# A change to a kernel

A Trainium2 kernel in Tile. Each change is traced through the code before it is run; then its result is given, and at the end why.

## The inputs

From the reference program:

~~~python
kernel_name = 'mk_seq_postln_d2_jaxref_r4_1926a8'
~~~

The reference program's inputs, by name, type and shape:

~~~text
L0_attn_x: float32 [4, 1024, 256]
L0_attn_conv_weight: float32 [256, 1, 4]
L0_attn_conv_bias: float32 [256]
L0_attn_Wr_w: float32 [256, 256]
L0_attn_Wr_b: float32 [256]
L0_attn_Wi_w: float32 [256, 256]
L0_attn_Wi_b: float32 [256]
L0_attn_log_a: float32 [256]
L0_attn_out_w: float32 [256, 256]
L0_attn_norm_w: float32 [256]
L0_ffn_W1: float32 [256, 1024]
L0_ffn_b1: float32 [1024]
L0_ffn_W2: float32 [1024, 256]
L0_ffn_b2: float32 [256]
L1_attn_in_proj_w: float32 [512, 256]
L1_attn_conv_w: float32 [256, 1, 4]
L1_attn_conv_b: float32 [256]
L1_attn_x_proj_w: float32 [33, 256]
L1_attn_dt_proj_w: float32 [256, 1]
L1_attn_dt_proj_b: float32 [256]
L1_attn_A_log: float32 [256, 16]
L1_attn_out_proj_w: float32 [256, 256]
L1_ffn_w1: float32 [256, 1024]
L1_ffn_b1: float32 [1024]
L1_ffn_w2: float32 [1024, 256]
L1_ffn_b2: float32 [256]
~~~

## The kernel

This version passes the check below.

~~~python
from contextlib import ExitStack
import concourse.bass as bass
import concourse.tile as tile
from concourse import mybir
from concourse.masks import make_identity
from concourse._compat import with_exitstack
F32 = mybir.dt.float32
F32R = mybir.dt.float32r
AF = mybir.ActivationFunctionType
ALU = mybir.AluOpType
P = 128
D = 256
T = 512
NS = 4
INTER = 1024
NI = INTER // P
NST = 16
LE_SET = "natural_log_exp_and_others"
@with_exitstack
def kernel_body(
    ctx: ExitStack,
    tc: tile.TileContext,
    x: bass.AP,
    conv0_w: bass.AP,
    conv0_b: bass.AP,
    wrT: bass.AP,
    wr_b: bass.AP,
    wiT: bass.AP,
    wi_b: bass.AP,
    log_a: bass.AP,
    out_wT: bass.AP,
    norm_w: bass.AP,
    f0_w1: bass.AP,
    f0_b1: bass.AP,
    f0_w2: bass.AP,
    f0_b2: bass.AP,
    in_projT: bass.AP,
    conv1_w: bass.AP,
    conv1_b: bass.AP,
    x_projT: bass.AP,
    dt_w: bass.AP,
    dt_b: bass.AP,
    a_log: bass.AP,
    out_projT: bass.AP,
    f1_w1: bass.AP,
    f1_b1: bass.AP,
    f1_w2: bass.AP,
    f1_b2: bass.AP,
    out: bass.AP,
):
    nc = tc.nc
    NB, L, _ = x.shape
    NHALF = L // T
    NBLK = NB * NHALF
    cp = ctx.enter_context(tc.tile_pool(name="const", bufs=1))
    wk = ctx.enter_context(tc.tile_pool(name="work", bufs=2))
    ps = ctx.enter_context(tc.tile_pool(name="psum", bufs=2, space=bass.MemoryType.PSUM))
    dr = ctx.enter_context(tc.tile_pool(name="dram", bufs=2, space=bass.MemoryType.DRAM))
    V, S, G, TE = nc.vector, nc.scalar, nc.gpsimd, nc.tensor
    def ctile(shape, name, dt=F32):
        return cp.tile(shape, dt, tag=name, name=name)
    uid = [0]
    def wtile(shape, tag, bufs, dt=F32):
        uid[0] += 1
        return wk.tile(shape, dt, tag=tag, name=f"{tag}_{uid[0]}", bufs=bufs)
    def ptile(shape, tag="mm", bufs=4):
        uid[0] += 1
        return ps.tile(shape, F32, tag=tag, name=f"{tag}_{uid[0]}", bufs=bufs)
    ident = ctile([P, P], "ident")
    make_identity(nc, ident)
    mhalf = ctile([P, NS], "mhalf")
    G.memset(mhalf, -0.5)
    lnhalf = ctile([P, 1], "lnhalf")
    G.memset(lnhalf, -0.6931471805599453)
    tiny = ctile([P, 1], "tiny")
    G.memset(tiny, 1e-18)
    def load_vec(src, name, n=2):
        t = ctile([P, n], name)
        nc.sync.dma_start(t, src.rearrange("(c p) -> p c", p=P))
        return t
    def load_mat(src, name, eng=None):
        k, m = src.shape
        t = ctile([P, k // P, m], name)
        (eng or nc.sync).dma_start(t, src.rearrange("(c p) m -> p c m", p=P))
        return t
    c0w = ctile([P, 2, 4], "c0w")
    nc.sync.dma_start(c0w, conv0_w.rearrange("(c p) k -> p c k", p=P))
    c0b = load_vec(conv0_b, "c0b")
    la = load_vec(log_a, "la")
    rb = load_vec(wr_b, "rb")
    ib = load_vec(wi_b, "ib")
    wr_sb = load_mat(wrT, "wr_sb")
    wi_sb = load_mat(wiT, "wi_sb")
    ow_sb = load_mat(out_wT, "ow_sb")
    nw = ctile([P, D], "nw")
    nc.sync.dma_start(nw, norm_w.partition_broadcast(P))
    V.tensor_scalar(rb, rb, 0.5, None, op0=ALU.mult)
    V.tensor_scalar(ib, ib, 0.5, None, op0=ALU.mult)
    sp = ctile([P, 2], "sp")
    sp2 = ctile([P, 2], "sp2")
    sp3 = ctile([P, 2], "sp3")
    rate = ctile([P, 2], "rate")
    rate_h = ctile([P, 2], "rate_h")
    clip_r = ctile([P, 2], "clip_r")
    clip_s = ctile([P, 2], "clip_s")
    S.activation(sp, la, AF.Abs)
    S.activation(sp, sp, AF.Exp, scale=-1.0)
    S.preload_act_table_set(LE_SET)
    S.activation(sp2, sp, AF.Ln, bias=1.0)
    V.tensor_scalar(sp3, sp, 1.0, -1.0, op0=ALU.add, op1=ALU.add)
    V.tensor_tensor(sp3, sp, sp3, ALU.subtract)
    V.tensor_tensor(sp2, sp2, sp3, ALU.add)
    V.tensor_scalar(sp3, la, -1.0, 0.0, op0=ALU.mult, op1=ALU.max)
    V.tensor_tensor(sp2, sp2, sp3, ALU.add)
    near = ctile([P, 2], "near")
    V.tensor_scalar(near, sp, 1.0, None, op0=ALU.add)
    V.reciprocal(sp, near)
    V.tensor_scalar(sp, sp, -1.0, 1.0, op0=ALU.mult, op1=ALU.add)
    V.tensor_scalar(sp3, sp, 0.25, 1.0 / 3.0, op0=ALU.mult, op1=ALU.add)
    V.tensor_tensor(sp3, sp3, sp, ALU.mult)
    V.scalar_tensor_tensor(sp3, sp3, 0.5, sp, op0=ALU.add, op1=ALU.mult)
    V.scalar_tensor_tensor(sp3, sp3, 1.0, sp, op0=ALU.add, op1=ALU.mult)
    V.tensor_tensor(sp3, sp3, sp2, ALU.subtract)
    V.tensor_scalar(near, la, 4.0, None, op0=ALU.is_gt)
    V.tensor_tensor(sp3, sp3, near, ALU.mult)
    V.tensor_tensor(sp2, sp2, sp3, ALU.add)
    V.tensor_scalar(rate, sp2, -8.0, -1e-30, op0=ALU.mult, op1=ALU.min)
    V.tensor_scalar(rate_h, rate, 0.5, None, op0=ALU.mult)
    V.tensor_scalar(sp3, rate, -1.0, None, op0=ALU.mult)
    V.reciprocal(sp2, sp3)
    V.tensor_scalar(clip_r, sp2, 32.23619130191664, None, op0=ALU.mult)
    V.tensor_scalar(clip_s, sp2, 160.0, None, op0=ALU.mult)
    def split(src, name, tag):
        k, m = src.shape
        kc = k // P
        hi = ctile([P, kc, m], name + "h", F32R)
        lo = ctile([P, kc, m], name + "l", F32R)
        for c in range(kc):
            st = wtile([P, NI, T], "hid", 1)
            st = st.rearrange("p a b -> p (a b)")[:, :m]
            nc.sync.dma_start(st, src[c * P : (c + 1) * P, :])
            G.tensor_copy(hi[:, c, :], st)
            V.tensor_tensor(lo[:, c, :], st, hi[:, c, :].bitcast(F32), ALU.subtract)
        return hi, lo
    def bias_rows(src, name):
        st = ctile([1, D], name + "s")
        nc.sync.dma_start(st, src.rearrange("(o d) -> o d", o=1))
        return st
    W1 = [None, None]
    W2 = [None, None]
    B1 = [None, None]
    B2 = [None, None]
    def load_ffn(i, w1, b1, w2, b2):
        W1[i] = split(w1, f"w1_{i}", "st")
        B1[i] = load_vec(b1, f"b1_{i}", NI)
        W2[i] = load_mat(w2, f"w2_{i}")
        t = ctile([P, D], f"b2_{i}")
        nc.sync.dma_start(t, b2.partition_broadcast(P))
        B2[i] = t
    load_ffn(0, f0_w1, f0_b1, f0_w2, f0_b2)
    ip_hi, ip_lo = split(in_projT, "ip", "st")
    c1w = ctile([P, 2, 4], "c1w")
    nc.sync.dma_start(c1w, conv1_w.rearrange("(c p) k -> p c k", p=P))
    c1b = load_vec(conv1_b, "c1b")
    xp_w = load_mat(x_projT, "xp_w")
    V.tensor_scalar(xp_w, xp_w, 0.5, None, op0=ALU.mult)
    dtw = load_vec(dt_w, "dtw")
    dtb = load_vec(dt_b, "dtb")
    a_sb = ctile([P, 2, NST], "a_sb")
    nc.sync.dma_start(a_sb, a_log.rearrange("(c p) n -> p c n", p=P))
    S.activation(a_sb, a_sb, AF.Exp)
    V.tensor_scalar(a_sb, a_sb, -1.0, None, op0=ALU.mult)
    op_sb = load_mat(out_projT, "op_sb")
    load_ffn(1, f1_w1, f1_b1, f1_w2, f1_b2)
    state = ctile([P, 2, NST], "state")
    carry_h = ctile([P, 2], "carry_h")
    carry_s = ctile([P, 2], "carry_s")
    halo0 = ctile([P, 2, 3], "halo0")
    halo1 = ctile([P, 2, 3], "halo1")
    def layernorm_stats(v, mv, s):
        st = wtile([P, 6], "bnst", 4)
        V.bn_stats(st, v[:, s, :])
        V.bn_aggr(mv[:, s, :], st)
    def layernorm_fin(v, mv, dst):
        nm = wtile([P, NS], "nm", 3)
        rs = wtile([P, NS], "rs", 3)
        G.tensor_scalar(nm, mv[:, :, 0], -1.0, None, op0=ALU.mult)
        G.tensor_scalar(rs, mv[:, :, 1], 1e-5, None, op0=ALU.add)
        G.tensor_tensor(rs, rs, mhalf, ALU.pow)
        for s in range(NS):
            G.tensor_scalar(dst[:, s, :], v[:, s, :], nm[:, s : s + 1], rs[:, s : s + 1],
                            op0=ALU.add, op1=ALU.mult)
    def transpose_split(src):
        hi = wtile([P, 2, T], "th", 1, F32R)
        lo = wtile([P, 2, T], "tl", 1, F32R)
        for c in range(2):
            pt = ptile([P, T])
            for s in range(NS):
                TE.transpose(pt[:, s * P : (s + 1) * P], src[:, s, c * P : (c + 1) * P], ident)
            S.copy(hi[:, c, :], pt)
            V.tensor_tensor(lo[:, c, :], pt, hi[:, c, :].bitcast(F32), ALU.subtract)
            yield
        return hi, lo
    def mm3(dst, lhs, rhs, lsl, rsl, kc=2):
        n = 0
        for a, b in ((0, 0), (0, 1), (1, 0)):
            for c in range(kc):
                TE.matmul(dst, lhs[a][:, c, lsl], rhs[b][:, c, rsl], start=(n == 0), stop=(n == 3 * kc - 1))
                n += 1
    def ffn(i, src):
        xt = yield from transpose_split(src)
        hid = wtile([P, NI, T], "hid", 1)
        for f in range(NI):
            ph = ptile([P, T])
            mm3(ph, W1[i], xt, slice(f * P, (f + 1) * P), slice(0, T))
            S.activation(hid[:, f, :], ph, AF.Relu, bias=B1[i][:, f : f + 1])
            yield
        v = wtile([P, NS, D], "v", 2)
        mv = wtile([P, NS, 2], "mv", 3)
        G.tensor_tensor(v, src, B2[i].rearrange("p (o d) -> p o d", o=1).to_broadcast([P, NS, D]), ALU.add)
        for s2 in range(NS // 2):
            po = ptile([P, 2, D])
            for q in range(2):
                s = 2 * s2 + q
                for f in range(NI):
                    TE.matmul(po[:, q, :], hid[:, f, s * P : (s + 1) * P], W2[i][:, f, :],
                              start=(f == 0), stop=(f == NI - 1))
                yield
            V.tensor_tensor(v[:, 2 * s2 : 2 * s2 + 2, :], po, v[:, 2 * s2 : 2 * s2 + 2, :], ALU.add)
            for q in range(2):
                layernorm_stats(v, mv, 2 * s2 + q)
            yield
        return v, mv
    def stage_a(k):
        b, half = divmod(k, NHALF)
        xn = wtile([P, NS, D], "xn", 1)
        nc.sync.dma_start(xn, x[b, half * T : (half + 1) * T, :].rearrange("(s p) d -> p s d", p=P))
        xcs = []
        for c in range(2):
            pt = ptile([P, T])
            for s in range(NS):
                TE.transpose(pt[:, s * P : (s + 1) * P], xn[:, s, c * P : (c + 1) * P], ident)
            xt = wtile([P, T + 3], f"xt{c}", 1)
            if half == 0:
                G.memset(xt[:, 0:3], 0.0)
            else:
                G.tensor_copy(xt[:, 0:3], halo0[:, c, :])
            S.copy(xt[:, 3 : T + 3], pt)
            if half < NHALF - 1:
                G.tensor_copy(halo0[:, c, :], xt[:, T : T + 3])
            xc = wtile([P, T], f"xc{c}", 1)
            V.tensor_scalar(xc, xt[:, 0:T], c0w[:, c, 0:1], c0b[:, c : c + 1], op0=ALU.mult, op1=ALU.add)
            for t in range(1, 4):
                V.scalar_tensor_tensor(xc, xt[:, t : t + T], c0w[:, c, t : t + 1], xc, op0=ALU.mult, op1=ALU.add)
            xcs.append(xc)
            yield
        rr, ee, tis = [], [], []
        for c in range(2):
            pr = ptile([P, T])
            for ci in range(2):
                TE.matmul(pr, wr_sb[:, ci, c * P : (c + 1) * P], xcs[ci], start=(ci == 0), stop=(ci == 1))
            thr = wtile([P, T], "a_thr", 2)
            S.activation(thr, pr, AF.Tanh, scale=0.5, bias=rb[:, c : c + 1])
            rr.append(thr)
            yield
            pi = ptile([P, T])
            for ci in range(2):
                TE.matmul(pi, wi_sb[:, ci, c * P : (c + 1) * P], xcs[ci], start=(ci == 0), stop=(ci == 1))
            thi = wtile([P, T], "a_thi", 2)
            S.activation(thi, pi, AF.Tanh, scale=0.5, bias=ib[:, c : c + 1])
            tis.append(thi)
            yield
        for c in range(2):
            e = wtile([P, T], "a_e", 2)
            S.activation(e, rr[c], AF.Exp, scale=rate[:, c : c + 1], bias=rate[:, c : c + 1])
            S.activation(e, e, AF.Relu, scale=-1.0, bias=1.0)
            G.tensor_scalar(rr[c], rr[c], 1.0, clip_r[:, c : c + 1], op0=ALU.add, op1=ALU.min)
            V.scalar_tensor_tensor(xcs[c], tis[c], 1.0, xcs[c], op0=ALU.add, op1=ALU.mult)
            ee.append(e)
            yield
        bb = xcs
        S.preload_act_table_set(LE_SET)
        for c in range(2):
            S.activation(ee[c], ee[c], AF.Ln, bias=tiny)
        hs = []
        for c in range(2):
            S.activation(ee[c], ee[c], AF.Exp, scale=0.5, bias=lnhalf)
            V.scalar_tensor_tensor(bb[c], ee[c], 5e-4, bb[c], op0=ALU.max, op1=ALU.mult)
            cum = wtile([P, T + 1], f"cum{c}", 1)
            if half == 0:
                G.memset(cum[:, 0:1], 0.0)
            else:
                G.tensor_copy(cum[:, 0:1], carry_s[:, c : c + 1])
            V.tensor_tensor_scan(cum[:, 1 : T + 1], rr[c], clip_s[:, c : c + 1].to_broadcast([P, T]),
                                 cum[:, 0:1], op0=ALU.add, op1=ALU.min)
            yield
            G.tensor_tensor(rr[c], cum[:, 1 : T + 1], cum[:, 0:T], ALU.subtract)
            S.activation(rr[c], rr[c], AF.Exp, scale=rate_h[:, c : c + 1])
            h = wtile([P, T], f"h{c}", 1)
            V.tensor_tensor_scan(h, rr[c], bb[c],
                                 0.0 if half == 0 else carry_h[:, c : c + 1], op0=ALU.mult, op1=ALU.add)
            if half < NHALF - 1:
                G.tensor_copy(carry_s[:, c : c + 1], cum[:, T : T + 1])
                G.tensor_copy(carry_h[:, c : c + 1], h[:, T - 1 : T])
            hs.append(h)
            yield
        v = wtile([P, NS, D], "v", 2)
        mv = wtile([P, NS, 2], "mv", 3)
        ms = wtile([P, NS], "ms", 2)
        pos = []
        for s2 in range(NS // 2):
            po = ptile([P, 2, D])
            for q in range(2):
                s = 2 * s2 + q
                for c in range(2):
                    TE.matmul(po[:, q, :], hs[c][:, s * P : (s + 1) * P], ow_sb[:, c, :],
                              start=(c == 0), stop=(c == 1))
                S.activation(v[:, s, :], po[:, q, :], AF.Square, accum_out=ms[:, s : s + 1])
            pos.append(po)
            yield
        G.tensor_scalar(ms, ms, 1.0 / D, 1e-6, op0=ALU.mult, op1=ALU.add)
        G.tensor_tensor(ms, ms, mhalf, ALU.pow)
        for s in range(NS):
            V.scalar_tensor_tensor(v[:, s, :], pos[s // 2][:, s % 2, :], ms[:, s : s + 1], nw,
                                   op0=ALU.mult, op1=ALU.mult)
            G.tensor_tensor(v[:, s, :], v[:, s, :], xn[:, s, :], ALU.add)
            layernorm_stats(v, mv, s)
        yield
        y = wtile([P, NS, D], "y1", 1)
        layernorm_fin(v, mv, y)
        yield
        return y
    def stage_b(k, y):
        v, mv = yield from ffn(0, y)
        x2 = wtile([P, NS, D], "x2", 2)
        layernorm_fin(v, mv, x2)
        yield
        return x2
    def stage_c(k, x2):
        b, half = divmod(k, NHALF)
        hi, lo = yield from transpose_split(x2)
        xss = []
        for c in range(2):
            pi = ptile([P, T])
            mm3(pi, (ip_hi, ip_lo), (hi, lo), slice(c * P, (c + 1) * P), slice(0, T))
            xi = wtile([P, T + 3], f"xt{c}", 1)
            if half == 0:
                G.memset(xi[:, 0:3], 0.0)
            else:
                G.tensor_copy(xi[:, 0:3], halo1[:, c, :])
            S.copy(xi[:, 3 : T + 3], pi)
            if half < NHALF - 1:
                G.tensor_copy(halo1[:, c, :], xi[:, T : T + 3])
            xs = wtile([P, T], f"u{c}", 2)
            th = wtile([P, T], "c_t", 2)
            V.tensor_scalar(xs, xi[:, 0:T], c1w[:, c, 0:1], c1b[:, c : c + 1], op0=ALU.mult, op1=ALU.add)
            for t in range(1, 4):
                V.scalar_tensor_tensor(xs, xi[:, t : t + T], c1w[:, c, t : t + 1], xs, op0=ALU.mult, op1=ALU.add)
            S.activation(th, xs, AF.Tanh, scale=0.5)
            V.scalar_tensor_tensor(xs, th, 1.0, xs, op0=ALU.add, op1=ALU.mult)
            xss.append(xs)
            yield
        g2 = wtile([P, NS, D], "g2", 1)
        for s2 in range(NS // 2):
            pz = ptile([P, 2, D])
            for q in range(2):
                s = 2 * s2 + q
                mm3(pz[:, q, :], (hi, lo), (ip_hi, ip_lo), slice(s * P, (s + 1) * P), slice(D, 2 * D))
            zs = g2[:, 2 * s2 : 2 * s2 + 2, :]
            S.activation(zs, pz, AF.Tanh, scale=0.5)
            V.scalar_tensor_tensor(zs, zs, 1.0, pz, op0=ALU.add, op1=ALU.mult)
            yield
        px = ptile([P, T])
        for c in range(2):
            TE.matmul(px[:33, :], xp_w[:, c, :], xss[c], start=(c == 0), stop=(c == 1))
        xp = wtile([33, T], "c_e", 2)
        S.copy(xp, px[:33, :])
        xd = dr.tile([17, T], F32, tag="xd", name=f"xd_{k}", bufs=2)
        nc.sync.dma_start(xd, xp[0:17, :])
        dtB = wtile([P, T], "dtB", 1)
        nc.sync.dma_start(dtB, xd[0].partition_broadcast(P))
        pc = ptile([P, NS, 33])
        for s in range(NS):
            TE.transpose(pc[:, s, :], xp[:, s * P : (s + 1) * P], ident[:33, :33])
        ct = wtile([P, NS, NST], "ct", 2)
        V.tensor_scalar(ct, pc[:, :, 17:33], 0.25, None, op0=ALU.mult)
        yield
        us, dts, dl = [], [], []
        for c in range(2):
            pre = wtile([P, T], f"dt{c}", 2)
            G.tensor_scalar(pre, dtB, dtw[:, c : c + 1], dtb[:, c : c + 1], op0=ALU.mult, op1=ALU.add)
            e = wtile([P, T], "c_e", 2)
            S.activation(e, pre, AF.Abs)
            S.activation(e, e, AF.Exp, scale=-1.0)
            dl.append((pre, e))
        yield
        S.preload_act_table_set(LE_SET)
        for c in range(2):
            pre, e = dl[c]
            t = wtile([P, T], "c_t", 2)
            S.activation(t, e, AF.Ln, bias=1.0)
            w = wtile([P, T], "dtB", 1)
            G.tensor_scalar(w, e, 1.0, -1.0, op0=ALU.add, op1=ALU.add)
            G.tensor_tensor(w, e, w, ALU.subtract)
            V.tensor_tensor(t, t, w, ALU.add)
            V.tensor_tensor(t, t, e, ALU.min)
            V.scalar_tensor_tensor(pre, pre, 0.0, t, op0=ALU.max, op1=ALU.add)
            V.tensor_tensor(xss[c], pre, xss[c], ALU.mult)
            us.append(xss[c])
            dts.append(pre)
            yield
        return xd, us, dts, ct, g2
    def stage_s(k, pre):
        half = k % NHALF
        xd, us, dts, ct, g2 = pre
        acc = wtile([P, NS, D], "acc", 1)
        bbs = {}
        def load_b(n):
            bb = wtile([P, T], "Bb", 4)
            nc.sync.dma_start(bb, xd[1 + n].partition_broadcast(P))
            bbs[n] = bb
        for n in range(3):
            load_b(n)
        for n in range(NST):
            if n + 3 < NST:
                load_b(n + 3)
            bb = bbs[n]
            hs = []
            for c in range(2):
                pa = ptile([P, T], "dA", 2)
                S.activation(pa, dts[c], AF.Exp, scale=a_sb[:, c, n : n + 1])
                db = wtile([P, T], "dB", 3)
                G.tensor_tensor(db, us[c], bb, ALU.mult)
                h = wtile([P, T], "hs", 4)
                V.tensor_tensor_scan(h, pa, db, 0.0 if half == 0 else state[:, c, n : n + 1],
                                     op0=ALU.mult, op1=ALU.add)
                if half < NHALF - 1:
                    G.tensor_copy(state[:, c, n : n + 1], h[:, T - 1 : T])
                hs.append(h)
            for s2 in range(NS // 2):
                pt = ptile([P, 2, D], "hT", 2)
                for q in range(2):
                    s = 2 * s2 + q
                    for c in range(2):
                        TE.transpose(pt[:, q, c * P : (c + 1) * P], hs[c][:, s * P : (s + 1) * P], ident)
                for q in range(2):
                    s = 2 * s2 + q
                    if n == 0:
                        V.tensor_scalar(acc[:, s, :], pt[:, q, :], ct[:, s, n : n + 1], None, op0=ALU.mult)
                    else:
                        V.scalar_tensor_tensor(acc[:, s, :], pt[:, q, :], ct[:, s, n : n + 1], acc[:, s, :],
                                               op0=ALU.mult, op1=ALU.add)
            yield
        return acc, g2
    def stage_d(k, acc, g2, x2):
        b, half = divmod(k, NHALF)
        G.tensor_tensor(g2, acc, g2, ALU.mult)
        ygs = []
        for c in range(2):
            pt = ptile([P, T])
            for s in range(NS):
                TE.transpose(pt[:, s * P : (s + 1) * P], g2[:, s, c * P : (c + 1) * P], ident)
            yg = wtile([P, T], "c_t", 2)
            S.copy(yg, pt)
            ygs.append(yg)
            yield
        v = wtile([P, NS, D], "v", 2)
        mv = wtile([P, NS, 2], "mv", 3)
        for s2 in range(NS // 2):
            po = ptile([P, 2, D])
            for q in range(2):
                s = 2 * s2 + q
                for c in range(2):
                    TE.matmul(po[:, q, :], ygs[c][:, s * P : (s + 1) * P], op_sb[:, c, :],
                              start=(c == 0), stop=(c == 1))
            V.tensor_tensor(v[:, 2 * s2 : 2 * s2 + 2, :], po, x2[:, 2 * s2 : 2 * s2 + 2, :], ALU.add)
            for q in range(2):
                layernorm_stats(v, mv, 2 * s2 + q)
            yield
        x3 = wtile([P, NS, D], "x3", 1)
        layernorm_fin(v, mv, x3)
        yield
        v, mv = yield from ffn(1, x3)
        layernorm_fin(v, mv, v)
        nc.sync.dma_start(out[b, half * T : (half + 1) * T, :].rearrange("(s p) d -> p s d", p=P), v)
        yield
    ys, x2s, pres, accs = {}, {}, {}, {}
    def run_a(k):
        ys[k] = yield from stage_a(k)
    def run_bc(k):
        x2s[k] = yield from stage_b(k, ys.pop(k))
        pres[k] = yield from stage_c(k, x2s[k])
    def run_s(k):
        accs[k] = yield from stage_s(k, pres.pop(k))
    def run_d(k):
        acc, g2 = accs.pop(k)
        yield from stage_d(k, acc, g2, x2s.pop(k))
    def chain(*gens):
        for g in gens:
            yield from g
    def weave(main, streams):
        n_main = NST
        done = [0.0] * len(streams)
        live = [True] * len(streams)
        for i, _ in enumerate(main):
            for j, (g, n) in enumerate(streams):
                while live[j] and done[j] < n * (i + 1) / n_main:
                    try:
                        next(g)
                        done[j] += 1
                    except StopIteration:
                        live[j] = False
        for j, (g, _) in enumerate(streams):
            for _ in g:
                pass
    N_STEPS = 64
    for _ in chain(run_a(0), run_bc(0)):
        pass
    if NBLK > 1:
        for _ in run_a(1):
            pass
    for j in range(NBLK):
        rest = []
        if j > 0:
            rest.append(run_d(j - 1))
        if j + 1 < NBLK:
            rest.append(run_bc(j + 1))
        if j + 2 < NBLK:
            rest.append(run_a(j + 2))
        weave(run_s(j), [(chain(*rest), N_STEPS)])
    for _ in run_d(NBLK - 1):
        pass
_OUTS = [((4, 1024, 256), "float32")]
def _layout(inputs):
    import numpy as np
    g = {k: np.asarray(v) for k, v in inputs.items()}
    xp = g["L1_attn_x_proj_w"]
    nst = (xp.shape[0] - 1) // 2
    xp = np.concatenate([xp[2 * nst :], xp[: 2 * nst]], axis=0)
    return [
        ("x", g["L0_attn_x"]),
        ("conv0_w", g["L0_attn_conv_weight"][:, 0, :]),
        ("conv0_b", g["L0_attn_conv_bias"]),
        ("wrT", g["L0_attn_Wr_w"].T),
        ("wr_b", g["L0_attn_Wr_b"]),
        ("wiT", g["L0_attn_Wi_w"].T),
        ("wi_b", g["L0_attn_Wi_b"]),
        ("log_a", g["L0_attn_log_a"]),
        ("out_wT", g["L0_attn_out_w"].T),
        ("norm_w", g["L0_attn_norm_w"]),
        ("f0_w1", g["L0_ffn_W1"]),
        ("f0_b1", g["L0_ffn_b1"]),
        ("f0_w2", g["L0_ffn_W2"]),
        ("f0_b2", g["L0_ffn_b2"]),
        ("in_projT", g["L1_attn_in_proj_w"].T),
        ("conv1_w", g["L1_attn_conv_w"][:, 0, :]),
        ("conv1_b", g["L1_attn_conv_b"]),
        ("x_projT", xp.T),
        ("dt_w", g["L1_attn_dt_proj_w"][:, 0]),
        ("dt_b", g["L1_attn_dt_proj_b"]),
        ("a_log", g["L1_attn_A_log"]),
        ("out_projT", g["L1_attn_out_proj_w"].T),
        ("f1_w1", g["L1_ffn_w1"]),
        ("f1_b1", g["L1_ffn_b1"]),
        ("f1_w2", g["L1_ffn_w2"]),
        ("f1_b2", g["L1_ffn_b2"]),
    ]
def kernel(**inputs):
    import numpy as _np
    import concourse.bacc as _bacc
    import concourse.tile as _tile
    from concourse import mybir as _mybir
    from concourse.bass_utils import run_bass_kernel_spmd as _run
    nc = _bacc.Bacc("TRN2", target_bir_lowering=False, num_devices=1)
    arrays, args = {}, []
    for name, a in _layout(inputs):
        a = _np.ascontiguousarray(a)
        arrays[f"in_{name}_dram"] = a
        args.append(nc.dram_tensor(f"in_{name}_dram", a.shape, _mybir.dt.from_np(a.dtype), kind="ExternalInput").ap())
    for i, (shape, dtype) in enumerate(_OUTS):
        dt = _mybir.dt.from_np(_np.dtype(dtype))
        args.append(nc.dram_tensor(f"out_{i}_dram", shape, dt, kind="ExternalOutput").ap())
    with _tile.TileContext(nc) as tc:
        kernel_body(tc, *args)
    r = _run(nc, [arrays], core_ids=[0])
    return r.results[0]["out_0_dram"]
~~~

## The check

Each version is built for the chip and then run in the instruction-level simulator with its race detector on. The run must end, and the outputs must be finite and agree with the reference within bounds. A version can fail by a data race, a semaphore race, a deadlock, NaN or inf, wrong values, a read of memory that it has not written, or a refusal by the build. The simulator fills memory that was never written with NaN and refuses most reads of bytes that still belong to an earlier tile. Tile gives a tile its slot at its first write; tiles of one tag take their slots in the order in which the code first writes them, while other ready work may be reordered; a deadlock over slots is found when the kernel is built.

## Change 1, to the kernel above

~~~diff
--- before.py
+++ after.py
@@ -16,6 +16,7 @@
 NI = INTER // P
 NST = 16
 LE_SET = "natural_log_exp_and_others"
+VERBOSE = True
 @with_exitstack
 def kernel_body(
     ctx: ExitStack,
@@ -142,10 +143,22 @@
             G.tensor_copy(hi[:, c, :], st)
             V.tensor_tensor(lo[:, c, :], st, hi[:, c, :].bitcast(F32), ALU.subtract)
         return hi, lo
+    ones = ctile([33, P], "ones", F32R)
+    fill = wtile([P, T], "dtB", 1)
+    G.memset(fill[:33, :P], 1.0)
+    G.memset(fill[:33, P : P + D], 0.0)
+    V.tensor_copy(ones, fill[:33, :P])
     def bias_rows(src, name):
-        st = ctile([1, D], name + "s")
-        nc.sync.dma_start(st, src.rearrange("(o d) -> o d", o=1))
-        return st
+        t = ctile([33, D], name, F32R)
+        V.tensor_copy(t, fill[:33, P : P + D])
+        st = wtile([P, T], "c_t", 2)
+        nc.sync.dma_start(st[0:1, 0:D], src.rearrange("(o d) -> o d", o=1))
+        nc.sync.dma_start(st[32:33, 0:D], src.rearrange("(o d) -> o d", o=1))
+        hi = wtile([P, T], "c_e", 2, F32R)
+        V.tensor_copy(t[0:1, :], st[0:1, 0:D])
+        V.tensor_copy(hi[32:33, 0:D], st[32:33, 0:D])
+        V.tensor_tensor(t[32:33, :], st[32:33, 0:D], hi[32:33, 0:D].bitcast(F32), ALU.subtract)
+        return t
     W1 = [None, None]
     W2 = [None, None]
     B1 = [None, None]
@@ -154,9 +167,7 @@
         W1[i] = split(w1, f"w1_{i}", "st")
         B1[i] = load_vec(b1, f"b1_{i}", NI)
         W2[i] = load_mat(w2, f"w2_{i}")
-        t = ctile([P, D], f"b2_{i}")
-        nc.sync.dma_start(t, b2.partition_broadcast(P))
-        B2[i] = t
+        B2[i] = bias_rows(b2, f"b2_{i}")
     load_ffn(0, f0_w1, f0_b1, f0_w2, f0_b2)
     ip_hi, ip_lo = split(in_projT, "ip", "st")
     c1w = ctile([P, 2, 4], "c1w")
@@ -181,25 +192,30 @@
         st = wtile([P, 6], "bnst", 4)
         V.bn_stats(st, v[:, s, :])
         V.bn_aggr(mv[:, s, :], st)
-    def layernorm_fin(v, mv, dst):
+    def layernorm_fin(v, mv, dst, eng):
         nm = wtile([P, NS], "nm", 3)
         rs = wtile([P, NS], "rs", 3)
         G.tensor_scalar(nm, mv[:, :, 0], -1.0, None, op0=ALU.mult)
         G.tensor_scalar(rs, mv[:, :, 1], 1e-5, None, op0=ALU.add)
         G.tensor_tensor(rs, rs, mhalf, ALU.pow)
+        if eng is S:
+            G.tensor_tensor(nm, nm, rs, ALU.mult)
         for s in range(NS):
-            G.tensor_scalar(dst[:, s, :], v[:, s, :], nm[:, s : s + 1], rs[:, s : s + 1],
-                            op0=ALU.add, op1=ALU.mult)
+            if eng is S:
+                S.activation(dst[:, s, :], v[:, s, :], AF.Identity, scale=rs[:, s : s + 1], bias=nm[:, s : s + 1])
+            else:
+                eng.tensor_scalar(dst[:, s, :], v[:, s, :], nm[:, s : s + 1], rs[:, s : s + 1],
+                                  op0=ALU.add, op1=ALU.mult)
     def transpose_split(src):
-        hi = wtile([P, 2, T], "th", 1, F32R)
-        lo = wtile([P, 2, T], "tl", 1, F32R)
+        hi = wtile([P, 2, T], "th", 2, F32R)
+        lo = wtile([P, 2, T], "tl", 2, F32R)
         for c in range(2):
             pt = ptile([P, T])
             for s in range(NS):
                 TE.transpose(pt[:, s * P : (s + 1) * P], src[:, s, c * P : (c + 1) * P], ident)
             S.copy(hi[:, c, :], pt)
             V.tensor_tensor(lo[:, c, :], pt, hi[:, c, :].bitcast(F32), ALU.subtract)
-            yield
+            yield 1.5
         return hi, lo
     def mm3(dst, lhs, rhs, lsl, rsl, kc=2):
         n = 0
@@ -214,23 +230,24 @@
             ph = ptile([P, T])
             mm3(ph, W1[i], xt, slice(f * P, (f + 1) * P), slice(0, T))
             S.activation(hid[:, f, :], ph, AF.Relu, bias=B1[i][:, f : f + 1])
-            yield
-        v = wtile([P, NS, D], "v", 2)
+            yield 1.4
         mv = wtile([P, NS, 2], "mv", 3)
-        G.tensor_tensor(v, src, B2[i].rearrange("p (o d) -> p o d", o=1).to_broadcast([P, NS, D]), ALU.add)
         for s2 in range(NS // 2):
             po = ptile([P, 2, D])
+            TE.matmul(po, ones, B2[i].rearrange("p (o d) -> p o d", o=1).to_broadcast([33, 2, D]), start=True, stop=False)
             for q in range(2):
                 s = 2 * s2 + q
                 for f in range(NI):
                     TE.matmul(po[:, q, :], hid[:, f, s * P : (s + 1) * P], W2[i][:, f, :],
-                              start=(f == 0), stop=(f == NI - 1))
-                yield
-            V.tensor_tensor(v[:, 2 * s2 : 2 * s2 + 2, :], po, v[:, 2 * s2 : 2 * s2 + 2, :], ALU.add)
+                              start=False, stop=(f == NI - 1))
+                    if f % 4 == 3:
+                        yield 1.8
+            sl = src[:, 2 * s2 : 2 * s2 + 2, :]
+            V.tensor_tensor(sl, po, sl, ALU.add)
             for q in range(2):
-                layernorm_stats(v, mv, 2 * s2 + q)
-            yield
-        return v, mv
+                layernorm_stats(src, mv, 2 * s2 + q)
+            yield 0.2
+        return src, mv
     def stage_a(k):
         b, half = divmod(k, NHALF)
         xn = wtile([P, NS, D], "xn", 1)
@@ -266,7 +283,8 @@
             pi = ptile([P, T])
             for ci in range(2):
                 TE.matmul(pi, wi_sb[:, ci, c * P : (c + 1) * P], xcs[ci], start=(ci == 0), stop=(ci == 1))
-            thi = wtile([P, T], "a_thi", 2)
+            thi = wtile([P, T + 1], "a_thi", 2)
+            thi = thi[:, 0:T]
             S.activation(thi, pi, AF.Tanh, scale=0.5, bias=ib[:, c : c + 1])
             tis.append(thi)
             yield
@@ -286,7 +304,7 @@
         for c in range(2):
             S.activation(ee[c], ee[c], AF.Exp, scale=0.5, bias=lnhalf)
             V.scalar_tensor_tensor(bb[c], ee[c], 5e-4, bb[c], op0=ALU.max, op1=ALU.mult)
-            cum = wtile([P, T + 1], f"cum{c}", 1)
+            cum = wtile([P, T + 1], "a_thi", 2)
             if half == 0:
                 G.memset(cum[:, 0:1], 0.0)
             else:
@@ -296,7 +314,7 @@
             yield
             G.tensor_tensor(rr[c], cum[:, 1 : T + 1], cum[:, 0:T], ALU.subtract)
             S.activation(rr[c], rr[c], AF.Exp, scale=rate_h[:, c : c + 1])
-            h = wtile([P, T], f"h{c}", 1)
+            h = bb[c]
             V.tensor_tensor_scan(h, rr[c], bb[c],
                                  0.0 if half == 0 else carry_h[:, c : c + 1], op0=ALU.mult, op1=ALU.add)
             if half < NHALF - 1:
@@ -304,7 +322,7 @@
                 G.tensor_copy(carry_h[:, c : c + 1], h[:, T - 1 : T])
             hs.append(h)
             yield
-        v = wtile([P, NS, D], "v", 2)
+        v = wtile([P, NS, D], "y1", 2)
         mv = wtile([P, NS, 2], "mv", 3)
         ms = wtile([P, NS], "ms", 2)
         pos = []
@@ -326,14 +344,13 @@
             G.tensor_tensor(v[:, s, :], v[:, s, :], xn[:, s, :], ALU.add)
             layernorm_stats(v, mv, s)
         yield
-        y = wtile([P, NS, D], "y1", 1)
-        layernorm_fin(v, mv, y)
+        layernorm_fin(v, mv, v, S)
         yield
-        return y
+        return v
     def stage_b(k, y):
         v, mv = yield from ffn(0, y)
         x2 = wtile([P, NS, D], "x2", 2)
-        layernorm_fin(v, mv, x2)
+        layernorm_fin(v, mv, x2, S)
         yield
         return x2
     def stage_c(k, x2):
@@ -402,7 +419,7 @@
             w = wtile([P, T], "dtB", 1)
             G.tensor_scalar(w, e, 1.0, -1.0, op0=ALU.add, op1=ALU.add)
             G.tensor_tensor(w, e, w, ALU.subtract)
-            V.tensor_tensor(t, t, w, ALU.add)
+            G.tensor_tensor(t, t, w, ALU.add)
             V.tensor_tensor(t, t, e, ALU.min)
             V.scalar_tensor_tensor(pre, pre, 0.0, t, op0=ALU.max, op1=ALU.add)
             V.tensor_tensor(xss[c], pre, xss[c], ALU.mult)
@@ -425,24 +442,22 @@
             if n + 3 < NST:
                 load_b(n + 3)
             bb = bbs[n]
-            hs = []
+            hs = wtile([P, 2, T], "hs", 2)
             for c in range(2):
                 pa = ptile([P, T], "dA", 2)
                 S.activation(pa, dts[c], AF.Exp, scale=a_sb[:, c, n : n + 1])
                 db = wtile([P, T], "dB", 3)
                 G.tensor_tensor(db, us[c], bb, ALU.mult)
-                h = wtile([P, T], "hs", 4)
-                V.tensor_tensor_scan(h, pa, db, 0.0 if half == 0 else state[:, c, n : n + 1],
+                V.tensor_tensor_scan(hs[:, c, :], pa, db, 0.0 if half == 0 else state[:, c, n : n + 1],
                                      op0=ALU.mult, op1=ALU.add)
-                if half < NHALF - 1:
-                    G.tensor_copy(state[:, c, n : n + 1], h[:, T - 1 : T])
-                hs.append(h)
+            if half < NHALF - 1:
+                V.tensor_copy(state[:, :, n : n + 1], hs[:, :, T - 1 : T])
             for s2 in range(NS // 2):
                 pt = ptile([P, 2, D], "hT", 2)
                 for q in range(2):
                     s = 2 * s2 + q
                     for c in range(2):
-                        TE.transpose(pt[:, q, c * P : (c + 1) * P], hs[c][:, s * P : (s + 1) * P], ident)
+                        TE.transpose(pt[:, q, c * P : (c + 1) * P], hs[:, c, s * P : (s + 1) * P], ident)
                 for q in range(2):
                     s = 2 * s2 + q
                     if n == 0:
@@ -452,19 +467,18 @@
                                                op0=ALU.mult, op1=ALU.add)
             yield
         return acc, g2
-    def stage_d(k, acc, g2, x2):
-        b, half = divmod(k, NHALF)
+    def stage_d1(k, acc, g2, x2):
         G.tensor_tensor(g2, acc, g2, ALU.mult)
         ygs = []
         for c in range(2):
             pt = ptile([P, T])
             for s in range(NS):
                 TE.transpose(pt[:, s * P : (s + 1) * P], g2[:, s, c * P : (c + 1) * P], ident)
-            yg = wtile([P, T], "c_t", 2)
+            yg = wtile([P, T], "yg", 2)
             S.copy(yg, pt)
             ygs.append(yg)
-            yield
-        v = wtile([P, NS, D], "v", 2)
+            yield 1.5
+        v = wtile([P, NS, D], "x3", 1)
         mv = wtile([P, NS, 2], "mv", 3)
         for s2 in range(NS // 2):
             po = ptile([P, 2, D])
@@ -476,15 +490,17 @@
             V.tensor_tensor(v[:, 2 * s2 : 2 * s2 + 2, :], po, x2[:, 2 * s2 : 2 * s2 + 2, :], ALU.add)
             for q in range(2):
                 layernorm_stats(v, mv, 2 * s2 + q)
-            yield
-        x3 = wtile([P, NS, D], "x3", 1)
-        layernorm_fin(v, mv, x3)
-        yield
+            yield 2.0
+        layernorm_fin(v, mv, v, S)
+        yield 1.5
+        return v
+    def stage_d2(k, x3):
+        b, half = divmod(k, NHALF)
         v, mv = yield from ffn(1, x3)
-        layernorm_fin(v, mv, v)
+        layernorm_fin(v, mv, v, S)
         nc.sync.dma_start(out[b, half * T : (half + 1) * T, :].rearrange("(s p) d -> p s d", p=P), v)
-        yield
-    ys, x2s, pres, accs = {}, {}, {}, {}
+        yield 1.5
+    ys, x2s, pres, accs, x3s = {}, {}, {}, {}, {}
     def run_a(k):
         ys[k] = yield from stage_a(k)
     def run_bc(k):
@@ -492,43 +508,47 @@
         pres[k] = yield from stage_c(k, x2s[k])
     def run_s(k):
         accs[k] = yield from stage_s(k, pres.pop(k))
-    def run_d(k):
+    def run_d1(k):
         acc, g2 = accs.pop(k)
-        yield from stage_d(k, acc, g2, x2s.pop(k))
+        x3s[k] = yield from stage_d1(k, acc, g2, x2s.pop(k))
+    def run_d2(k):
+        yield from stage_d2(k, x3s.pop(k))
     def chain(*gens):
         for g in gens:
             yield from g
-    def weave(main, streams):
-        n_main = NST
+    def weave(main, n_main, streams):
         done = [0.0] * len(streams)
         live = [True] * len(streams)
         for i, _ in enumerate(main):
             for j, (g, n) in enumerate(streams):
                 while live[j] and done[j] < n * (i + 1) / n_main:
-                    try:
-                        next(g)
-                        done[j] += 1
-                    except StopIteration:
+                    w = next(g, -1.0)
+                    if w is not None and w < 0:
                         live[j] = False
+                    else:
+                        done[j] += 1.0 if w is None else w
         for j, (g, _) in enumerate(streams):
-            for _ in g:
-                pass
-    N_STEPS = 64
+            for w in g:
+                done[j] += 1.0 if w is None else w
+        if VERBOSE:
+            print("weights", done)
     for _ in chain(run_a(0), run_bc(0)):
         pass
     if NBLK > 1:
         for _ in run_a(1):
             pass
     for j in range(NBLK):
-        rest = []
+        s1, s2 = [], []
+        if j + 1 < NBLK:
+            s1.append(run_bc(j + 1))
         if j > 0:
-            rest.append(run_d(j - 1))
-        if j + 1 < NBLK:
-            rest.append(run_bc(j + 1))
+            s2.append(run_d1(j - 1))
         if j + 2 < NBLK:
-            rest.append(run_a(j + 2))
-        weave(run_s(j), [(chain(*rest), N_STEPS)])
-    for _ in run_d(NBLK - 1):
+            s2.append(run_a(j + 2))
+        if j > 0:
+            s2.append(run_d2(j - 1))
+        weave(run_s(j), NST, [(chain(*s1), 48.0), (chain(*s2), 60.0)])
+    for _ in chain(run_d1(NBLK - 1), run_d2(NBLK - 1)):
         pass
 _OUTS = [((4, 1024, 256), "float32")]
 def _layout(inputs):
~~~

### Trace

**Step 1. The hunks in order.**
- `VERBOSE = True`; it only gates a print.
- `ones` [33,128] F32R and `fill` (tag `dtB`, 1 buf) are added. `bias_rows` builds a [33,256] F32R tile through `c_t` and `c_e`.
- `B2[i]` becomes that tile.
- `layernorm_fin` gains `eng` and an `AF.Identity` path.
- `th` and `tl` go from 1 to 2 bufs, and the yields gain weights.
- `ffn`: the bias enters `po` by matmul, tag `v` goes, and the residual is added into `src` in place.
- `stage_a`: `a_thi` is one column wider, `cum` moves to tag `a_thi`, `h = bb[c]`, and `v` takes tag `y1` with 2 bufs.
- `stage_c`: one add moves to G.
- `stage_s`: `hs` is [P,2,T] with 2 bufs, and the state copy moves to V.
- `stage_d` splits into d1 (tags `yg`, `x3`) and d2.
- `weave` runs two streams, s1 at 48.0 and s2 at 60.0. Stream s2 is d1(j-1), a(j+2), d2(j-1).

**Step 2. Bias tile.** Are all 33 rows written before `TE.matmul(po, ones, B2[i]...)`? `V.tensor_copy(t, fill[:33, P : P + D])` zeroes all of them. Rows 0 and 32 then receive the rounded value and the remainder. `hi[32:33, 0:D]` is written just before it is read. The remainder's operands both start at partition 32, so they share a quadrant. The sum over K gives row0 + row32, which is the bias. The next `dtB` tile comes in `stage_c`, after both `load_ffn` calls, so `fill` is not overtaken.

**Step 3. PSUM accumulation.** `po` is [128,2,256] fp32 = 2048 bytes, one bank. The bias matmul with `start=True` covers all 512 columns and sets their bits. The Trainium skill's PSUM page says that a matmul without the first flag adds where the bit is set. Both q groups then use `start=False`, so nothing clears the other half. The result is bias + product in each half.

**Step 4. Normalisation.** With S, nm = -mean·rs and the output is rs·v + nm, equal to (v - mean)·rs. `S` is one bound object, so `eng is S` holds. In place, each element goes to its own address.

**Step 5. In-place FFN.** Could `src` be altered before its transposes read it? `transpose_split(src)` is emitted first and the add later, so the tracked WAR holds. `sl` has shape [128,2,256], the same as `po`.

**Step 6. Stage a.** `a_thi` order is thi0, thi1, cum0, cum1. The thi tiles are last read in `V.scalar_tensor_tensor(xcs[c], tis[c], ...)`, before either cum is written. The scan into `h = bb[c]` writes where it has just read `bb[c]`. Tag `y1` with 2 bufs holds y(j+1) and y(j+2); y(j) is already finished.

**Step 7. State copy.** `state[:, :, n : n + 1]` and `hs[:, :, T - 1 : T]` are both [128,2,1]. The scans read the old state only when half is 1, where no copy occurs.

**Step 8. Space.** Per partition: `th`/`tl` +8 KiB, `y1` gains one tile of 4 KiB, `yg` +4 KiB, `ones` +0.5 KiB. Removed: `v` 8 KiB, `cum` about 4 KiB, `h` 4 KiB. The net is small.

**Step 9. Tag `hid`, 1 buf, across the streams.** Can the ffn in bc(j+1) and the ffn in d2(j-1) overlap? Formerly one chain held both, so they never did. Now they sit in s1 and s2.

The output shape gives NB = 4, L = 1024, NHALF = 2, NBLK = 8. After main step i, s1 runs to 3·(i+1) and s2 to 3.75·(i+1).

The s1 running totals are:
- transposes: 1.5, 3.0
- f0..f7: 4.4, 5.8, 7.2, 8.6, 10.0, 11.4, 12.8, 14.2
- po0 opened: 16.0, then 17.8, 19.6, 21.4, 21.6
- po1 opened: 23.4, then 25.2, 27.0, 28.8 (last reads of `hid`)

**Step 10. Middle trips, j = 1..5.** The s2 totals are d1 8.5, then a(j+2) with 16 unit yields to 24.5, then transposes 26.0 and 27.5, then f0 at 28.9. At i=6 the limit 26.25 lets both transposes go. At i=7 the limit 30 admits f0 and f1. In that same i=7, s1 (limit 24) has already emitted 21.6, 23.4 and 25.2, so po1 is opened before d2's first `ph`. The remaining readers of bc's `hid` need no further `mm` slot. d2's first write of `hid` simply waits for them. These trips close, by one step's margin.

**Step 11. Trip j = 6.** Here `j + 2 < NBLK` is false, so s2 has no run_a. Stream s1 is still run_bc(7). The s2 totals are d1(5): 1.5, 3.0, 5.0, 7.0, 8.5; d2(5) transposes 10.0, 11.5; then f0..f7: 12.9, 14.3, 15.7, 17.1, 18.5, 19.9, 21.3, 22.7.

Emission by step:
- i=1: s1 f0, f1, f2 (bc(7) first writes `hid`); s2 finishes d1.
- i=2: s1 f3, f4; s2 both transposes.
- i=3: s1 f5, f6; s2 (limit 15) f0, f1, f2.
- i=4: s1 f7 and po0; s2 (limit 18.75) f3, f4, f5.
- i=5: s1 continues po0; s2 f6, f7.
- i=7: s1 opens po1.

**Step 12. Do the slots resolve?** `hid` has one slot, held by bc(7) until the po1 matmuls have read it. Every d2 `ph` is evacuated by `S.activation(hid[:, f, :], ph, AF.Relu, ...)` into d2's own `hid`, which has no slot before then. So each d2 `ph` that is written keeps its `mm` slot.

Tag `mm` has 4 bufs. Its first-write order is: ...bc f5, bc f6, d2 f0, d2 f1, d2 f2, bc f7, bc po0, d2 f3, d2 f4, ..., bc po1.
- d2 f0, f1, f2 take three slots and hold them.
- bc f7 and then po0 pass through the fourth. po0 is freed by its add.
- d2 f3 takes the fourth and holds it.
- d2 f4 has no slot, and po1 stands behind it in the tag's order.

**Step 13. Can reordering escape?** Other ready work may move, but tiles of one tag are first written in code order, so po1 cannot precede d2 f0..f3. The cycle is: po1 needs an `mm` slot; the four are held by d2's `ph` tiles; their readers need the `hid` slot; its release needs po1's matmuls. Nothing outside stage emission feeds this cycle. `th`/`tl` with 2 bufs let both FFNs hold their inputs at once, so d2's W1 matmuls really can start.

**Step 14. Remaining places.** `g2` (1 buf) blocks two `pz` tiles of `stage_c` until d1(j), as in a single chain. px and pc use the other two `mm` slots, and bc(j+2)'s transposes then pass, so d1(j) gets through. `x2` with 2 bufs is released by d1, which s2 emits early.

**Step 15. Weighing.** Arithmetic, operands and space show no fault. The slot cycle at j = 6 follows from the printed weights and the tag order, on any schedule, and would be met while the kernel is built. The forecast is a deadlock over `hid` and `mm`.

Verdict before the run: it deadlocks (chance of passing: 6 in 100).

### Result

The version deadlocked.

~~~text
DeadlockException: Deadlock detected!
Tile hid_1629_7026 (needed by I-7034, InstActivation from kernel.py::232) is waiting for a slot of tag 'hid' of pool 'work' (bufs=1); all of that tag's slots are held by hid_1596_6875.
Tile mm_1645_7102 (needed by I-7103, InstMatmult from kernel.py::224) is waiting for a slot of tag 'mm' of pool 'psum' (bufs=4); all of that tag's slots are held by mm_1630_7027, mm_1631_7035, mm_1632_7043, mm_1644_7094.
If the tiles on a line above must be live at the same time, raise bufs= for their tag or give some of them another tag.
  line 603, in kernel: with _tile.TileContext(nc) as tc:
~~~

## Trying a fix

Steps 11 and 12 found it: `hid_1596` is bc(7)'s, `hid_1629` is d2(5)'s, `mm_1630`, `mm_1631`, `mm_1632` and `mm_1644` are d2 f0 to f3, and `mm_1645` is f4, ahead of po1. A repair must keep the two FFNs from interleaving; 16 KiB more for `hid` would not fit.

~~~diff
--- before.py
+++ after.py
@@ -547,5 +547,5 @@
             s2.append(run_a(j + 2))
         if j > 0:
-            s2.append(run_d2(j - 1))
+            (s1 if j + 1 < NBLK else s2).append(run_d2(j - 1))
         weave(run_s(j), NST, [(chain(*s1), 48.0), (chain(*s2), 60.0)])
     for _ in chain(run_d1(NBLK - 1), run_d2(NBLK - 1)):
~~~

With d2 behind bc in s1, `hid` is written by one stream. It starts after s1's total of 41, at i=13, while d1 ends at i=2, so `x3s` is filled; trip 7 keeps d1 before d2 in s2. Two `pz` tiles may hold `mm` slots while d2 passes through the others. SBUF stays near 206 KiB of 208. The main risk is a hidden fault in the new bias matmul or in the values. Chance of passing: 85 in 100.

The patched version stopped with an error in the simulator.

~~~text
RuntimeError: I-438: start=False matmul into mm_56_428 outside an open accumulation group in that PSUM bank (none started, already stopped, or the data belongs to another group): missing start=True?
~~~

### A second try, on top of the first

The run shows that the first fault is gone: the version builds, and another fault that the deadlock hid now shows in the simulator. The message names a `start=False` matmul, I-438, into `mm_56_428`. In `ffn` the bias matmul opens one group over all 512 columns of `po`. The q = 0 loop then ends with `stop=(f == NI - 1)`, which closes that group. The q = 1 loop begins with `start=False` and nothing reopens it. The count likely fits: after 428 come the bias matmul as 429, eight for q = 0 as 430 to 437, and the first of q = 1 as 438. The change's `start=False, stop=(f == NI - 1)` set it off. Only the last matmul of q = 1 may stop; a second `start=True` would discard the bias. No other printed group shares one start between halves.

~~~diff
--- before.py
+++ after.py
@@ -240,5 +240,5 @@
                 for f in range(NI):
                     TE.matmul(po[:, q, :], hid[:, f, s * P : (s + 1) * P], W2[i][:, f, :],
-                              start=False, stop=(f == NI - 1))
+                              start=False, stop=(q == 1 and f == NI - 1))
                     if f % 4 == 3:
                         yield 1.8
~~~

One start and one stop now frame the bias matmul and all sixteen products, so q = 1 falls in an open group and adds to its bias. `po` is read only after both halves, so no read meets the open group. Tiles, slots and the space total are unchanged, so the slot order that built still holds. What remains is a fault in later stages or in the values, neither of which the stopped run reached. Chance of passing: 87 in 100.

The patched version passed the check.

The run confirms that both faults are gone for the check; the patched version was not run on a chip. Moving `run_d2` cures the slot cycle. The last patch only quiets the check: it changes where `stop` stands, not what is added. "A repair must keep the two FFNs from interleaving" is false: separate PSUM tags would also break the cycle. Given up is that overlap, in trips 1 to 5 too. The weight 48.0 still lacks `run_d2`'s share.

## Why change 1 failed

The deciding rule, that tiles of one tag are first written in code order, is the check's stated rule. A slot is released only after its last reader, so a reader that needs a later tile of a full tag can close a cycle. In the original kernel one chain ran `run_d` before `run_bc`, so two FFNs were never open together.

The second fault has its own rule: the simulator takes a `start=False` matmul written as in this kernel only in an open group of that PSUM bank, and such a matmul's `stop` on a part of the bank closes it. Before the change each half of `po` had its own `start=(f == 0)`. The Trainium skill's PSUM page says that the last-matmul flag has no observable effect on the hardware, so on trn2 the bits stay set and q = 1 would still add to its bias.

On a chip. The build stops while the instructions are being ordered, so no program exists and nothing reaches a chip.

The trace in hindsight. The forecast of a deadlock was right, and steps 11 to 13 decided it.

Step 10's conclusion for j = 1..5 stands, with the margin that it names. bc opens po1 in i = 7, before d2's f0 and f1 in the same i. At i = 8 only those two `ph` tiles would stand before po1, and it would still find a slot. At i = 9 d2's f0 to f4 would stand before it, and the cycle would close.

Step 3 followed `start` through both halves but not `stop`, and step 15's "Arithmetic, operands and space show no fault" overlooked the refusal that the first try's run brought out. The sum that step 3 expects is borne out by the patched version, which passed.

The deadlock message names no tile of tag `g2`, so it does not contradict step 14's account.

To carry over. When one chain of stages is split into interleaved streams, recount the emission on every trip whose set of stages differs, such as the last ones where a stage drops out, and check whether two users of a one-slot tag can meet while sharing a PSUM tag whose later tile the slot's release needs. When several matmul loops share one start, written as here, this simulator wants one stop as well, on the last matmul of all.
